# A change to a kernel

A Trainium2 kernel in raw Bass. Each change is traced through the code before it is run; then its result is given, and at the end why.

## The inputs

The reference program's inputs, by name, type and shape:

~~~text
L0_attn_x: float32 [4, 512, 128]
L0_attn_W_in: float32 [128, 512]
L0_attn_conv_w: float32 [256, 4]
L0_attn_conv_b: float32 [256]
L0_attn_W_x: float32 [256, 33]
L0_attn_dt_w: float32 [256]
L0_attn_dt_b: float32 [256]
L0_attn_A_log: float32 [256, 16]
L0_attn_D: float32 [256]
L0_attn_W_out: float32 [256, 128]
L0_ffn_Wp: float32 [128, 128]
L0_ffn_bp: float32 [128]
L0_ffn_We: float32 [8, 128, 128]
L0_ffn_be: float32 [8, 128]
L0_ffn_Vg: float32 [8, 128, 64]
L0_c: float32 [4, 128]
L0_wmod: float32 [128, 768]
~~~

## The kernel

This version passes the check below. Parts that the changes do not touch are left out, as marked.

~~~python
from contextlib import ExitStack
import numpy as np
import concourse.bass as bass
from concourse import mybir
ALU = mybir.AluOpType
ACT = mybir.ActivationFunctionType
AX = mybir.AxisListType.X
F32 = mybir.dt.float32
BF16 = mybir.dt.bfloat16
P = 128
NB = 4
T = 512
NT = T // P
DI = 256
NH = DI // P
NS = 16
KC = 4
NE = 8
RV = 64
NP3 = 3
NPART = NS * NP3 + NP3
C_AT = 64
EPS = 1e-5
SMALL = {"selE": NE, "conv_b": NH, "dt_w": NH, "dt_b": NH, "D": NH, "A_log": NH * NS, "conv_w": NH * KC, "low": 8, "sel": NS + 1, "tri": NE * NE}
EARLY = ["vec_ln1", "act_rstd1", "vec_xn1", "pe_xT", "act_hT"]
HEAD = EARLY + ["pe_x0", "pe_x1", "act_x0", "act_x1", "vec_c0", "act_t0", "vec_x0", "vec_c1", "act_t1", "vec_x1",
                "pe_ssm", "act_hi", "vec_u", "act_mid", "sp_c", "vec_parts", "pe_delta", "act_soft", "vec_soft",
                "soft_sum", "soft_add", "delta_x"]
LEAD = {"vec_ln1": -6, "act_rstd1": -5, "vec_xn1": -4, "pe_xT": -2, "act_hT": -2,
        "pe_x0": 0, "act_x0": 0, "vec_c0": 0.5, "pe_x1": 0.6, "act_x1": 0.6, "act_t0": 1, "vec_c1": 1, "pe_z0": 1,
        "vec_x0": 2, "act_t1": 2, "act_z0": 2, "vec_z0": 2, "vec_x1": 2, "pe_z1": 3, "act_z1": 3, "vec_z1": 3,
        "pe_ssm": 4, "act_hi": 4, "sp_c": 4, "vec_u": 5, "act_mid": 6, "vec_parts": 7, "pe_delta": 8, "act_soft": 8,
        "vec_soft": 9, "soft_sum": 9.5, "soft_add": 10, "delta_x": 11}
LAG = {"vec_y": 1, "pool_g": 2, "pe_wout": 5.4, "vec_x2": 5.6, "act_rstd2": 6.6, "vec_xn2": 7.4, "pe_xT2": 9, "act_h2T": 9,
       "pe_r0": 10, "act_r0": 10, "pe_r1": 11, "act_r1": 11, "pe_r2": 12, "act_r2": 12, "pe_r3": 13, "act_r3": 13,
       "vec_clamp": 14, "act_sqrt": 15, "vec_gate1": 16, "act_gexp": 17, "vec_gate2": 18, "pe_wT": 20, "act_wT": 20,
       "pe_o": 21}
for _e in range(NE):
    LAG |= {f"pe_b{_e}": 21 + _e, f"vec_h{_e}": 21 + _e}
    if _e >= 2:
        LAG[f"pe_a{_e - 2}"] = 21 + _e
LAG |= {f"pe_a{NE - 2}": 29, f"pe_a{NE - 1}": 30, "vec_out": 31, "pool_out": 31, "sp_out": 31}
FIT = [0.95, 0.75, 0.48]
SETUP = {"pe_z0": 0, "pe_z1": 0, "act_z0": 0, "vec_z0": 0, "act_z1": 0, "vec_z1": 0, "pe_gate0": 4, "pe_gate1": 4, "vec_gates": 5, "pool_wog": 6, "pe_V0": 8, "pe_V1": 8, "vec_V": 9}
def plan():
    steps = [[] for _ in range(NB * NS)]
    for name, n in SETUP.items():
        steps[n].append((name, 0))
    for q in range(NB - 1):
        fit = FIT[q]
        for name, n in LAG.items():
            steps[NS * (q + 1) + int(n * fit)].append((name, q))
    for q in range(1, NB):
        for name, n in LEAD.items():
            steps[max(NS * (q - 1) + int(n), 0)].append((name, q))
    order = [("modulate", 0)] + [(name, 0) for name in HEAD] + [("first", 0)]
    for s, pieces in enumerate(steps):
        order += [("scan", s), *pieces]
    return order + [("last", 0)] + [(name, NB - 1) for name in LAG]
C_AHEAD = 4
AHEAD = 3
BEHIND = 3
NG = 3
W9_AT = 32
def bank_plan(order, shared_banks):
    uses, turn = {}, []
    for name, q in order:
        if name in shared_banks:
            count, sem, per, first = shared_banks[name]
            for i in range(count):
                k = len(turn)
                before = turn[k - NG] if k >= NG else None
                uses.setdefault((name, q), []).append((k % NG, before))
                turn.append((sem, per * q + first + i))
    return uses
def adaln_mamba_experts(nc, x, W_in, smalls, W_x, W_out, We_Wp, be_bp, VgT, cT, wmod, eye, C_dram, out):
    order = plan()
    with ExitStack() as ctx:
        def sb(name, shape, dt=F32):
            return ctx.enter_context(nc.sbuf_tensor(name, shape, dt))
        def ps(name, shape):
            return ctx.enter_context(nc.psum_tensor(name, shape, F32))
        ND, NX, NHB, NPB, NC, NW = 4, 4, 4, 4, 5, 3
        def sem(name):
            return ctx.enter_context(nc.semaphore(name))
# ... lines 86 to 89 left out
        (c_in, wm_in, ident_in, small_in, win_in, wx_in, wo_in, v_in, w9_in, b9_in) = map(sem, (
            "c_in", "wm_in", "ident_in", "small_in", "win_in", "wx_in", "wo_in", "v_in", "w9_in",
            "b9_in"))
# ... lines 93 to 103 left out
            "xT_done", "hT_ready", "x_done", "z_done", "xin_ready", "tap_done", "conv_done",
            "xth_ready", "xconv_ready", "zth_ready", "zgate_ready"))
        (ssm_done, C_rows_ready, C_stored, hi_ready, rest_ready, mid_ready, parts_ready, delta_done,
         dabs_ready, softin_half, softin_ready, dexp_ready, dw1_ready, dcor_ready, dlog_ready,
         dsum_ready, delta_ready, dx_ready) = map(sem, (
            "ssm_done", "C_rows_ready", "C_stored", "hi_ready", "rest_ready", "mid_ready",
            "parts_ready", "delta_done", "dabs_ready", "softin_half", "softin_ready", "dexp_ready",
            "dw1_ready", "dcor_ready", "dlog_ready", "dsum_ready", "delta_ready", "dx_ready"))
        (Bps_ready, dA_half, dA_ready, dBx_ready, scan_done, prod_ready, nsum_done) = map(sem, (
            "Bps_ready", "dA_half", "dA_ready", "dBx_ready", "scan_done", "prod_ready",
            "nsum_done"))
        (y_ready, yg_ready, wout_done, x2_ready, xT2_done, h2T_ready) = map(sem, (
            "y_ready", "yg_ready", "wout_done", "x2_ready", "xT2_done", "h2T_ready"))
# ... lines 117 to 122 left out
            "gs_ready", "gr_ready", "rw_ready", "msk_ready", "keep_ready", "fw_ready", "sw_ready",
            "swz_ready", "rsw_ready", "w_ready", "w_hi_ready", "w_part0", "w_rest_ready",
            "w_mid_ready", "w_part1", "w_parts_ready", "wT_done", "wTp_ready", "wT_ready"))
        (o_start, b_done, wh_ready, a_done, acc_ready, out_ready, stored) = map(sem, (
            "o_start", "b_done", "wh_ready", "a_done", "acc_ready", "out_ready", "stored"))
        normT_done = [xT_done, xT2_done]
        shared_banks = {
            "pe_xT": (1, hT_ready, 1, 1), "pe_x0": (1, conv_done, 2, 1), "pe_x1": (1, conv_done, 2, 2),
            "pe_z0": (1, zgate_ready, 2, 1), "pe_z1": (1, zgate_ready, 2, 2), "pe_ssm": (1, rest_ready, 1, 1),
            "pe_delta": (1, softin_ready, 1, 1), "pe_wout": (1, x2_ready, 1, 1), "pe_xT2": (1, h2T_ready, 1, 1),
            "pe_wT": (1, wT_ready, 1, 1), **{f"pe_b{e}": (1, wh_ready, NE, e + 1) for e in range(NE)},
            "pe_gate0": (1, gates_read, 2, 1), "pe_gate1": (1, gates_read, 2, 2),
            "pe_V0": (1, M_ready, 2, 1), "pe_V1": (1, M_ready, 2, 2),
# ... lines 136 to 138 left out
        Win = sb("Win", [P, 2 * DI])
# ... lines 140 to 144 left out
        convb, dtw, dtb, Dsk = (part_of[k] for k in ("conv_b", "dt_w", "dt_b", "D"))
# ... lines 146 to 153 left out
        A = sb("A", [P, NH, NS])
        Wo = sb("Wo", [P, NH, P])
        Wog = sb("Wog", [P, NB, NH, P])
        W9 = sb("W9", [P, (NE + 1) * P])
        b9 = sb("b9", [W9_AT + NE + 1, P])
        V = sb("V", [RV, NE, P])
        M = sb("M", [P, NE, P])
        c_sb = sb("c_sb", [P, NB])
        c_th = sb("c_th", [P, NB])
# ... lines 163 to 166 left out
        mod1 = sb("mod1", [P, 4, NB])
# ... lines 168 to 174 left out
        lnv = sb("lnv", [P, 2, NT])
        rstd = sb("rstd", [P, 2, NT])
        xn = sb("xn", [P, 2, NT, P])
        hT = sb("hT", [P, T])
        h2T = sb("h2T", [P, NB, T])
        xch = sb("xch", [P, NH, T])
        th = sb("th", [P, NH, T])
        xconv = sb("xconv", [P, 2, NH, T])
# ... lines 183 to 186 left out
        dexp = sb("dexp", [P, NH, T])
        drel = sb("drel", [P, NH, T])
        dlog = sb("dlog", [P, NH, T])
        dw1 = sb("dw1", [P, NH, T])
        delta = sb("delta", [P, 2, NH, T])
        dx = sb("dx", [P, 2, NH, T])
# ... lines 193 to 225 left out
        wT9_all = sb("wT9_all", [P, T])
        wT9 = wT9_all[0:W9_AT + NE + 1, :]
        wh = sb("wh", [P, NW, T])
        graw = wT9_all
        acc = sb("acc", [P, NT, P])
        gsgn = acc[:, :, :].rearrange("p j o -> p (j o)")
        Bps = [ps(f"Bps{i}", [P, T]) for i in range(2)]
        Yps = ps("Yps", [P, NH, T])
        Ops = ps("Ops", [P, T])
        G = [ps(f"G{i}", [P, T]) for i in range(NG)]
# ... lines 236 to 248 left out
        def _(sp):
            for dst, src, landed in loads:
                sp.dma_start(dst, src).then_inc(landed, 16)
            def load_C(s):
                sp.wait_ge(C_stored, 16 * (s // NS + 1))
                if s >= NC:
                    sp.wait_ge(prod_ready, s - NC + 1)
                sp.dma_start(C_sb[:, s % NC], C_dram[s // NS, s % NS].partition_broadcast(P)
                             ).then_inc(C_in[s % NC], 16)
            for name, q in order:
                if name == "sp_c":
                    sp.wait_ge(C_rows_ready, q + 1)
                    sp.dma_start(C_dram[q], C_rows).then_inc(C_stored, 16)
                elif name == "first":
                    for s in range(C_AHEAD):
                        load_C(s)
                elif name == "scan":
                    if q + C_AHEAD <= last_s:
                        load_C(q + C_AHEAD)
                elif name == "sp_out":
                    sp.wait_ge(out_ready, q + 1)
                    sp.dma_start(out[q].rearrange("(j p) i -> p j i", p=P), x_sb[:, q]).then_inc(stored, 16)
            sp.wait_ge(stored, 16 * NB)
        def soft_sum(eng, q):
            eng.wait_ge(dcor_ready, q + 1)
            eng.wait_ge(dlog_ready, q + 1)
            eng.tensor_tensor(dlog[:, :, :], dlog[:, :, :], dw1[:, :, :], ALU.subtract).then_inc(dsum_ready, 1)
        def soft_add(eng, q):
            eng.wait_ge(dsum_ready, q + 1)
            eng.wait_ge(softin_ready, q + 1)
            if q >= 2:
                eng.wait_ge(dA_ready, NS * (q - 1))
            eng.tensor_tensor(delta[:, q % 2], dlog[:, :, :], drel[:, :, :], ALU.add).then_inc(delta_ready, 1)
        def delta_x(eng, q):
            eng.wait_ge(delta_ready, q + 1)
            eng.wait_ge(xconv_ready, 2 * (q + 1))
            if q >= 2:
                eng.wait_ge(dBx_ready, NS * (q - 1))
            eng.tensor_tensor(dx[:, q % 2], delta[:, q % 2], xconv[:, q % 2], ALU.mult).then_inc(dx_ready, 1)
        @block.gpsimd
        def _(pool):
            pool.memset(w41[:, :, :], 0.0).then_inc(w41_clear, 1)
            pool.wait_ge(w41_clear, 1)
            pool.memset(w41[:, :, W9_AT + NE:], 1.0).then_inc(w41_one, 1)
            for i in range(ND):
                pool.memset(dA[:, i, :, 0:1], 0.0).then_inc(reset_ready, 1)
            pool.wait_ge(small_in, 16)
            pool.tensor_copy(sel[:, :], selc).then_inc(sel_ready, 1)
            pool.tensor_copy(selE[:, :], part_of["selE"]).then_inc(sel_ready, 1)
            pool.wait_ge(wo_in, 16)
            pool.tensor_scalar(Wo[:, :, :], Wo[:, :, :], 0.5, 1.0, ALU.mult, ALU.mult).then_inc(Woh_ready, 1)
            for name, q in order:
                if name == "scan":
                    s = q
                    pool.wait_ge(scan_done, s + 1)
                    pool.wait_ge(C_in[s % NC], 16 * (s // NC + 1))
                    if s >= NPB:
                        pool.wait_ge(nsum_done, s - NPB + 1)
                    pool.tensor_tensor(prod[:, s % NPB], hs[:, s % NHB],
                                       C_sb[:, s % NC].unsqueeze(1).to_broadcast([P, NH, T]),
                                       ALU.mult).then_inc(prod_ready, 1)
                elif name == "pool_wog":
                    pool.wait_ge(gates_ready, 2)
                    pool.wait_ge(Woh_ready, 1)
                    for b in range(NB):
                        pool.tensor_tensor(Wog[:, b], Wo[:, :, :],
                                           gate[:, b, 0].unsqueeze(1).to_broadcast([P, NH, P]),
                                           ALU.mult).then_inc(Wog_ready, 1)
                elif name == "soft_sum" and q > 0:
                    soft_sum(pool, q)
                elif name == "soft_add" and q > 0:
                    soft_add(pool, q)
                elif name == "delta_x" and q > 0:
                    delta_x(pool, q)
                elif name == "pool_g":
                    pool.wait_ge(y_ready, 2 * (q + 1))
                    pool.wait_ge(zgate_ready, 2 * (q + 1))
                    if q > 0:
                        pool.wait_ge(wout_done, q)
                    pool.tensor_tensor(y2[:, :, :], y2[:, :, :], zz[:, q % 2], ALU.mult).then_inc(yg_ready, 1)
                elif name == "pool_out":
                    pool.wait_ge(acc_ready, q + 1)
                    pool.tensor_tensor(x_sb[:, q], acc[:, :, :], x_sb[:, q], ALU.add).then_inc(out_ready, 1)
        @block.scalar
        def _(act):
            act.preload_act_table_set("natural_log_exp_and_others")
            act.wait_ge(c_in, 16)
            act.activation(c_th[:, :], c_sb[:, :], ACT.Exp, scale=-1.0).then_inc(cth_ready, 1)
            act.wait_ge(small_in, 16)
            act.activation(convbh[:, :], convb[:, :], ACT.Copy, scale=0.5).then_inc(convbh_ready, 1)
            act.activation(Ae[:, :, :], Al[:, :, :], ACT.Exp).then_inc(Ae_ready, 1)
            def exps(s):
                q, n = divmod(s, NS)
                act.wait_ge(delta_ready, q + 1)
                act.wait_ge(A_ready, 1)
                act.wait_ge(reset_ready, ND)
                if s >= ND:
                    act.wait_ge(scan_done, s - ND + 1)
                for h in range(NH):
                    act.activation(dA[:, s % ND, h, 1:T], delta[:, q % 2, h, 1:T], ACT.Exp,
                                   scale=A[:, h, n:n + 1]).then_inc(dA_half if h == 0 else dA_ready, 1)
            def rstd_of(which, q):
                act.wait_ge(stats_ready[which], NT * (q + 1))
                if q > 0:
                    act.wait_ge(rstd_ready[which], q)
                act.activation(lnv[:, which], mv[:, which, :, 1], ACT.Ln, bias=low[:, 2:3]).then_inc(lnv_ready[which], 1)
                act.wait_ge(lnv_ready[which], q + 1)
                if q > 0:
                    act.wait_ge(xn_ready[which], NT * q)
                act.activation(rstd[:, which], lnv[:, which], ACT.Exp, scale=-0.5).then_inc(rstd_ready[which], 1)
            for name, q in order:
                g = banks.get(("pe_" + name[4:], q)) if name.startswith("act_") else None
# ... lines 361 to 366 left out
                elif name == "modulate":
                    act.wait_ge(mod_done, 1)
                    act.copy(mod[:, :, :], Yps[:, 0, 0:16].rearrange("p (k b) -> p k b", k=4)).then_inc(mod_ready, 1)
                    act.activation(mod1[:, :, :], Yps[:, 0, 0:16].rearrange("p (k b) -> p k b", k=4), ACT.Identity,
                                   bias=1.0).then_inc(mod_ready, 1)
                elif name == "act_rstd1":
                    rstd_of(0, q)
                elif name == "act_rstd2":
                    rstd_of(1, q)
                elif name == "act_hT":
                    g = banks[("pe_xT", q)]
                    act.wait_ge(xT_done, q + 1)
                    act.wait_ge(mod_ready, 2)
                    if q > 0:
                        act.wait_ge(x_done, 2 * q)
                        act.wait_ge(z_done, 2 * q)
                    act.activation(hT[:, :], G[g[0][0]][:, :], ACT.Identity, scale=mod1[:, 1, q:q + 1],
                                   bias=mod[:, 0, q:q + 1]).then_inc(hT_ready, 1)
                elif name == "act_h2T":
                    g = banks[("pe_xT2", q)]
                    act.wait_ge(xT2_done, q + 1)
                    act.activation(h2T[:, q], G[g[0][0]][:, :], ACT.Identity, scale=mod1[:, 3, q:q + 1],
                                   bias=mod[:, 2, q:q + 1]).then_inc(h2T_ready, 1)
                elif name in ("act_x0", "act_x1"):
                    h = int(name[-1])
                    k = 2 * q + h
                    act.wait_ge(x_done, k + 1)
                    act.wait_ge(taps_ready, 1)
                    act.wait_ge(convbh_ready, 1)
# ... lines 396 to 424 left out
                elif name == "act_mid":
                    act.wait_ge(rest_ready, q + 1)
                    if q > 0:
                        act.wait_ge(parts_ready, q)
                    act.copy(mid[0:NPART, :], rest).then_inc(mid_ready, 1)
                elif name == "act_soft":
                    g = G[banks[("pe_delta", q)][0][0]]
                    act.wait_ge(delta_done, q + 1)
                    if q > 0:
                        act.wait_ge(dcor_ready, q)
                    for h in range(NH):
                        act.activation(dexp[:, h], g[:, :], ACT.Abs, scale=dtw[:, h:h + 1],
                                       bias=dtb[:, h:h + 1]).then_inc(dabs_ready, 1)
                    if q > 0:
                        act.wait_ge(delta_ready, q)
                    for h in range(NH):
                        act.activation(drel[:, h], g[:, :], ACT.Relu, scale=dtw[:, h:h + 1], bias=dtb[:, h:h + 1]
                                       ).then_inc(softin_half if h == 0 else softin_ready, 1)
                    act.wait_ge(dabs_ready, 2 * (q + 1))
                    act.activation(dexp[:, :, :], dexp[:, :, :], ACT.Exp, scale=-1.0).then_inc(dexp_ready, 1)
                    act.wait_ge(dexp_ready, q + 1)
                    if q > 0:
                        act.wait_ge(delta_ready, q)
                    act.activation(dlog[:, :, :], dexp[:, :, :], ACT.Ln, bias=1.0).then_inc(dlog_ready, 1)
                elif name[:5] == "act_r":
                    j = int(name[-1])
                    for i in range(2):
# ... lines 452 to 455 left out
                        for e in range(4):
                            act.activation(G[g[i][0]][:, e * P:(e + 1) * P], G[g[i][0]][:, e * P:(e + 1) * P], ACT.Square,
                                           accum_out=r2[:, q, j, 4 * i + e:4 * i + e + 1]
                                           ).then_inc(sq_some if e < 3 else sq_done, 1)
                elif name == "act_sqrt":
                    act.wait_ge(clamp_ready, q + 1)
# ... lines 462 to 468 left out
                elif name == "act_gexp":
                    act.wait_ge(gd_ready, q + 1)
                    if q > 0:
                        act.wait_ge(rw_ready, q)
                    act.activation(ge[:, :, :], gd[:, :, :], ACT.Exp).then_inc(ge_ready, 1)
                elif name == "act_wT":
                    g = G[g[0][0]]
                    act.wait_ge(wT_done, q + 1)
                    if q > 0:
                        act.wait_ge(b_done, NE * q)
                        act.wait_ge(o_start, q)
                    act.copy(wTp[:, :], g[0:NP3 * NE, :]).then_inc(wTp_ready, 1)
                    act.copy(wT9[W9_AT:, :], g[W9_AT:W9_AT + NE + 1, :]).then_inc(wT_ready, 1)
        @block.vector
        def _(vec):
            vec.wait_ge(c_in, 16)
            vec.wait_ge(cth_ready, 1)
            vec.tensor_scalar(c_h[:, :], c_th[:, :], 1.0, None, ALU.add).then_inc(ch_ready, 1)
            vec.wait_ge(ch_ready, 1)
            vec.reciprocal(c_th[:, :], c_h[:, :]).then_inc(csig_ready, 1)
            vec.wait_ge(csig_ready, 1)
            vec.tensor_tensor(c_s[:, :], c_th[:, :], c_sb[:, :], ALU.mult).then_inc(cs_ready, 1)
            vec.wait_ge(small_in, 16)
            vec.tensor_scalar(taps[:, :, :], conv_w, 0.5, None, ALU.mult).then_inc(taps_ready, 1)
            vec.wait_ge(Ae_ready, 1)
            vec.tensor_scalar(A[:, :, :], Ae[:, :, :], -1.0, None, ALU.mult).then_inc(A_ready, 1)
            def dbx(s):
                q = s // NS
                vec.wait_ge(Bps_ready, s + 1)
                vec.wait_ge(dx_ready, q + 1)
                if s >= NX:
                    vec.wait_ge(scan_done, s - NX + 1)
                vec.tensor_tensor(dBx[:, s % NX], dx[:, q % 2], Bps[s % 2][:, :].unsqueeze(1).to_broadcast([P, NH, T]),
                                  ALU.mult).then_inc(dBx_ready, 1)
            def stats_of(which, q, src):
                if q > 0:
                    vec.wait_ge(bn_ready[which], NT * q)
                    vec.wait_ge(stats_ready[which], NT * q)
                for j in range(NT):
                    vec.bn_stats(stats[:, which, j], src[:, q, j]).then_inc(bn_ready[which], 1)
                if q > 0:
                    vec.wait_ge(rstd_ready[which], q)
                    vec.wait_ge(xn_ready[which], NT * q)
                for j in range(NT):
                    vec.wait_ge(bn_ready[which], NT * q + j + 1)
                    vec.bn_aggr(mv[:, which, j], stats[:, which, j]).then_inc(stats_ready[which], 1)
            def norm_of(which, q, src):
                vec.wait_ge(rstd_ready[which], q + 1)
                vec.wait_ge(stats_ready[which], NT * (q + 1))
                if q > 0:
                    vec.wait_ge(normT_done[which], q)
                for j in range(NT):
                    vec.tensor_scalar(xn[:, which, j], src[:, q, j], mv[:, which, j, 0:1], rstd[:, which, j:j + 1],
                                      ALU.subtract, ALU.mult).then_inc(xn_ready[which], 1)
            for name, q in order:
# ... lines 524 to 545 left out
                elif name in ("vec_c0", "vec_c1"):
# ... lines 547 to 550 left out
                    for i in range(1, KC):
                        if k > 0 or i > 1:
                            vec.wait_ge(tap_done, 2 * k + i - 1)
                        vec.scalar_tensor_tensor(xch[:, h, i:], g[:, :T - i], taps[:, h, KC - 1 - i:KC - i],
                                                 xch[:, h, i:], ALU.mult, ALU.add
                                                 ).then_inc(tap_done if i < KC - 1 else conv_done, 1)
                elif name in ("vec_x0", "vec_x1"):
                    h = int(name[-1])
                    k = 2 * q + h
                    vec.wait_ge(xth_ready, k + 1)
                    if q >= 2:
                        vec.wait_ge(y_ready, 2 * (q - 1))
                        vec.wait_ge(dx_ready, q - 1)
                    vec.scalar_tensor_tensor(xconv[:, q % 2, h], th[:, h], 1.0, xch[:, h], ALU.add,
                                             ALU.mult).then_inc(xconv_ready, 1)
                elif name in ("vec_z0", "vec_z1"):
                    h = int(name[-1])
# ... lines 568 to 574 left out
                elif name == "vec_u":
                    g = banks[("pe_ssm", q)]
                    vec.wait_ge(hi_ready, q + 1)
                    if q > 0:
                        vec.wait_ge(mid_ready, q)
                        vec.wait_ge(parts_ready, q)
                    vec.scalar_tensor_tensor(rest, hi[0:NPART, :], low[0:NPART, 0:1],
                                             G[g[0][0]][0:NPART, :], ALU.mult, ALU.add).then_inc(rest_ready, 1)
                elif name == "vec_parts":
                    vec.wait_ge(mid_ready, q + 1)
                    if q >= 2:
                        vec.wait_ge(Bps_ready, NS * (q - 1))
                        vec.wait_ge(delta_done, q - 1)
                    vec.scalar_tensor_tensor(parts[0:NPART, q % 2], mid[0:NPART, :], low[0:NPART, 1:2],
                                             rest, ALU.mult, ALU.add).then_inc(parts_ready, 1)
                elif name == "vec_soft":
                    vec.wait_ge(dexp_ready, q + 1)
                    if q > 0:
                        vec.wait_ge(dsum_ready, q)
                    vec.tensor_scalar(dw1[:, :, :], dexp[:, :, :], 1.0, None, ALU.add).then_inc(dw1_ready, 1)
                    vec.wait_ge(dw1_ready, q + 1)
                    vec.scalar_tensor_tensor(dw1[:, :, :].rearrange("p h t -> p (h t)"),
                                             dw1[:, :, :].rearrange("p h t -> p (h t)"), -1.0,
                                             dexp[:, :, :].rearrange("p h t -> p (h t)"), ALU.add, ALU.subtract
                                             ).then_inc(dcor_ready, 1)
                elif name == "soft_sum" and q == 0:
                    soft_sum(vec, q)
                elif name == "soft_add" and q == 0:
                    soft_add(vec, q)
                elif name == "delta_x" and q == 0:
                    delta_x(vec, q)
                elif name == "vec_gates":
                    for i in range(2):
                        b = banks[(f"pe_gate{i}", 0)][0][0]
# ... lines 609 to 612 left out
                        vec.wait_ge(gates_read, i + 1)
                        vec.tensor_scalar(gsgn, graw[:, :], 0.0, 2.0, ALU.is_ge, ALU.mult).then_inc(gsgn_twice, 1)
                        vec.wait_ge(gsgn_twice, i + 1)
                        vec.tensor_scalar(gsgn, gsgn, -1.0, None, ALU.add).then_inc(gsgn_ready, 1)
# ... lines 617 to 737 left out
        def _(pe):
            def shared(name, q, i=0):
                bank, before = banks[(name, q)][i]
                if before is not None:
                    pe.wait_ge(*before)
                return G[bank]
            def bcast_B(s):
                q, n = divmod(s, NS)
                pe.wait_ge(parts_ready, q + 1)
                pe.wait_ge(sel_ready, 2)
                if s >= 2:
                    pe.wait_ge(dBx_ready, s - 1)
                pe.matmul(Bps[s % 2][:, :], sel[0:NPART, n:n + 1].to_broadcast([NPART, P]), parts[0:NPART, q % 2], start=True, stop=True
                          ).then_inc(Bps_ready, 1)
            def nsum(s):
                q, n = divmod(s, NS)
                pe.wait_ge(prod_ready, s + 1)
                if n == 0:
                    pe.wait_ge(mod_ready, 2)
                    if q > 0:
                        pe.wait_ge(y_ready, 2 * q)
                for h in range(NH):
                    mm = pe.matmul(Yps[:, h], ident[:, :], prod[:, s % NPB, h], start=(n == 0), stop=(n == NS - 1))
                mm.then_inc(nsum_done, 1)
# ... lines 762 to 767 left out
            for name, q in order:
# ... lines 769 to 785 left out
                elif name == "pe_xT2":
                    g = shared(name, q)
                    pe.wait_ge(xn_ready[1], NT * (q + 1))
                    for j in range(NT):
                        mm = pe.transpose(g[:, j * P:(j + 1) * P], xn[:, 1, j], ident[:, :])
                    mm.then_inc(xT2_done, 1)
                elif name in ("pe_x0", "pe_x1"):
                    h = int(name[-1])
                    g = shared(name, q)
                    pe.wait_ge(hT_ready, q + 1)
                    pe.wait_ge(win_in, 16)
                    pe.matmul(g[:, :], Win[:, h * P:(h + 1) * P], hT[:, :], start=True, stop=True).then_inc(x_done, 1)
                elif name in ("pe_z0", "pe_z1"):
                    h = int(name[-1])
                    g = shared(name, q)
                    pe.matmul(g[:, :], Win[:, DI + h * P:DI + (h + 1) * P], hT[:, :], start=True, stop=True
                              ).then_inc(z_done, 1)
                elif name == "pe_ssm":
                    g = shared(name, q)
                    pe.wait_ge(wx_in, 16)
                    pe.wait_ge(xconv_ready, 2 * (q + 1))
                    for h in range(NH):
                        mm = pe.matmul(g[0:C_AT + NS, :], Wx[:, h], xconv[:, q % 2, h], start=(h == 0), stop=(h == NH - 1))
                    mm.then_inc(ssm_done, 1)
                elif name == "pe_delta":
                    g = shared(name, q)
# ... lines 812 to 848 left out
                elif name == "pe_wT":
# ... lines 850 to 853 left out
                    for j in range(NT):
                        mm = pe.transpose(g[0:W9_AT + NE + 1, j * P:(j + 1) * P], w41[:, j], ident[:, :])
                    mm.then_inc(wT_done, 1)
                elif name == "pe_o":
                    pe.wait_ge(w9_in, 16)
                    pe.wait_ge(b9_in, 16)
                    pe.wait_ge(wT_ready, q + 1)
                    pe.wait_ge(h2T_ready, q + 1)
                    if q > 0:
                        pe.wait_ge(acc_ready, q)
                    for j in range(NT):
                        pe.matmul(Ops[:, j * P:(j + 1) * P], h2T[:, q, j * P:(j + 1) * P], W9[:, NE * P:],
                                  start=(j == 0), stop=False, skip_group_check=True)
                        mm = pe.matmul(Ops[:, j * P:(j + 1) * P], wT9[W9_AT:, j * P:(j + 1) * P], b9[W9_AT:, :],
                                       start=False, stop=False, skip_group_check=True)
                    mm.then_inc(o_start, 1)
                elif name[:4] == "pe_b":
                    e = int(name[-1])
                    g = shared(name, q)
                    pe.wait_ge(wTp_ready, q + 1)
                    pe.matmul(g[:, :], selE[0:NP3 * NE, e:e + 1].to_broadcast([NP3 * NE, P]), wTp[:, :], start=True,
                              stop=True).then_inc(b_done, 1)
                elif name[:4] == "pe_a":
                    e = int(name[-1])
                    pe.wait_ge(wh_ready, NE * q + e + 1)
                    for j in range(NT):
                        mm = pe.matmul(Ops[:, j * P:(j + 1) * P], wh[:, (NE * q + e) % NW, j * P:(j + 1) * P], W9[:, e * P:(e + 1) * P],
                                       start=False, stop=(e == NE - 1), skip_group_check=True)
                    mm.then_inc(a_done, 1)
def kernel(L0_attn_x, L0_attn_W_in, L0_attn_conv_w, L0_attn_conv_b, L0_attn_W_x, L0_attn_dt_w, L0_attn_dt_b,
# ... lines 884 to 886 left out
    def halves(a):
        return a.reshape(NH, P).T
# ... lines 889 to 926 left out
    for name, a in arrays.items():
        a = np.ascontiguousarray(a)
        ins["in_" + name] = a
        args.append(nc.dram_tensor("in_" + name, a.shape, mybir.dt.from_np(a.dtype), kind="ExternalInput").ap())
    out = nc.dram_tensor("out", (NB, T, P), F32, kind="ExternalOutput").ap()
    C_dram = nc.dram_tensor("C_dram", (NB, NS, T), F32, kind="Internal").ap()
# ... lines 933 to 935 left out
~~~

## The check

Each version is built for the chip and then run in the instruction-level simulator with its race detector on. The run must end, and the outputs must be finite and agree with the reference within bounds. A version can fail by a data race, a semaphore race, a deadlock, NaN or inf, wrong values, a read of memory that it has not written, or a refusal by the build. The simulator fills memory that was never written with NaN and refuses most reads of bytes that still belong to an earlier tile.

## Change 1, to the kernel above

~~~diff
--- before.py
+++ after.py
@@ -23,25 +23,31 @@
 EPS = 1e-5
 SMALL = {"selE": NE, "conv_b": NH, "dt_w": NH, "dt_b": NH, "D": NH, "A_log": NH * NS, "conv_w": NH * KC, "low": 8, "sel": NS + 1, "tri": NE * NE}
 EARLY = ["vec_ln1", "act_rstd1", "vec_xn1", "pe_xT", "act_hT"]
-HEAD = EARLY + ["pe_x0", "pe_x1", "act_x0", "act_x1", "vec_c0", "act_t0", "vec_x0", "vec_c1", "act_t1", "vec_x1",
-                "pe_ssm", "act_hi", "vec_u", "act_mid", "sp_c", "vec_parts", "pe_delta", "act_soft", "vec_soft",
-                "soft_sum", "soft_add", "delta_x"]
+HEAD = [(name, 0) for name in EARLY] + [("vec_ln1", 1), ("pe_x0", 0), ("pe_x1", 0), ("act_rstd1", 1), ("vec_xn1", 1)] + [
+    (name, 0) for name in (
+        "act_x0", "vec_c0", "act_x1", "act_t0", "vec_x0", "vec_c1", "act_t1", "vec_x1",
+        "pe_z0", "pe_ssm", "pe_z1", "act_z0", "vec_z0", "act_z1", "vec_z1", "act_hi", "vec_u", "act_mid", "sp_c")] + [
+    ("pe_xT", 1), ("act_hT", 1)] + [
+    (name, 0) for name in (
+        "vec_parts", "pe_delta", "act_soft0", "act_soft1", "vec_soft0", "soft_sum0", "soft_add0", "delta_x0",
+        "vec_soft1", "soft_sum1", "soft_add1", "delta_x1")] + [("first", 0)]
 LEAD = {"vec_ln1": -6, "act_rstd1": -5, "vec_xn1": -4, "pe_xT": -2, "act_hT": -2,
         "pe_x0": 0, "act_x0": 0, "vec_c0": 0.5, "pe_x1": 0.6, "act_x1": 0.6, "act_t0": 1, "vec_c1": 1, "pe_z0": 1,
         "vec_x0": 2, "act_t1": 2, "act_z0": 2, "vec_z0": 2, "vec_x1": 2, "pe_z1": 3, "act_z1": 3, "vec_z1": 3,
-        "pe_ssm": 4, "act_hi": 4, "sp_c": 4, "vec_u": 5, "act_mid": 6, "vec_parts": 7, "pe_delta": 8, "act_soft": 8,
-        "vec_soft": 9, "soft_sum": 9.5, "soft_add": 10, "delta_x": 11}
+        "pe_ssm": 4, "act_hi": 4, "sp_c": 4, "vec_u": 5, "act_mid": 6, "vec_parts": 7, "pe_delta": 8, "act_soft0": 8,
+        "act_soft1": 8, "vec_soft0": 9, "vec_soft1": 9, "soft_sum0": 9.5, "soft_add0": 9.5, "soft_sum1": 10,
+        "soft_add1": 10, "delta_x0": 11, "delta_x1": 11}
 LAG = {"vec_y": 1, "pool_g": 2, "pe_wout": 5.4, "vec_x2": 5.6, "act_rstd2": 6.6, "vec_xn2": 7.4, "pe_xT2": 9, "act_h2T": 9,
        "pe_r0": 10, "act_r0": 10, "pe_r1": 11, "act_r1": 11, "pe_r2": 12, "act_r2": 12, "pe_r3": 13, "act_r3": 13,
-       "vec_clamp": 14, "act_sqrt": 15, "vec_gate1": 16, "act_gexp": 17, "vec_gate2": 18, "pe_wT": 20, "act_wT": 20,
-       "pe_o": 21}
+       "pe_o": 20, "vec_clamp": 14, "act_sqrt": 15, "vec_gate1": 16, "act_gexp": 17, "vec_gate2": 18, "pe_wT": 20,
+       "act_wT": 20, "pe_bias": 21}
 for _e in range(NE):
     LAG |= {f"pe_b{_e}": 21 + _e, f"vec_h{_e}": 21 + _e}
     if _e >= 2:
         LAG[f"pe_a{_e - 2}"] = 21 + _e
 LAG |= {f"pe_a{NE - 2}": 29, f"pe_a{NE - 1}": 30, "vec_out": 31, "pool_out": 31, "sp_out": 31}
 FIT = [0.95, 0.75, 0.48]
-SETUP = {"pe_z0": 0, "pe_z1": 0, "act_z0": 0, "vec_z0": 0, "act_z1": 0, "vec_z1": 0, "pe_gate0": 4, "pe_gate1": 4, "vec_gates": 5, "pool_wog": 6, "pe_V0": 8, "pe_V1": 8, "vec_V": 9}
+SETUP = {"pe_gate0": 5, "pe_gate1": 5, "vec_gates": 5, "pool_wog": 6, "pe_V0": 7, "pe_V1": 7, "vec_V": 7}
 def plan():
     steps = [[] for _ in range(NB * NS)]
     for name, n in SETUP.items():
@@ -52,8 +58,9 @@
             steps[NS * (q + 1) + int(n * fit)].append((name, q))
     for q in range(1, NB):
         for name, n in LEAD.items():
-            steps[max(NS * (q - 1) + int(n), 0)].append((name, q))
-    order = [("modulate", 0)] + [(name, 0) for name in HEAD] + [("first", 0)]
+            if (name, q) not in HEAD:
+                steps[NS * (q - 1) + int(n)].append((name, q))
+    order = [("modulate", 0)] + HEAD
     for s, pieces in enumerate(steps):
         order += [("scan", s), *pieces]
     return order + [("last", 0)] + [(name, NB - 1) for name in LAG]
@@ -104,10 +111,10 @@
             "xT_done", "hT_ready", "x_done", "z_done", "xin_ready", "tap_done", "conv_done",
             "xth_ready", "xconv_ready", "zth_ready", "zgate_ready"))
         (ssm_done, C_rows_ready, C_stored, hi_ready, rest_ready, mid_ready, parts_ready, delta_done,
-         dabs_ready, softin_half, softin_ready, dexp_ready, dw1_ready, dcor_ready, dlog_ready,
+         dabs_ready, softin_ready, dexp_ready, dw1_ready, dcor_ready, dlog_ready,
          dsum_ready, delta_ready, dx_ready) = map(sem, (
             "ssm_done", "C_rows_ready", "C_stored", "hi_ready", "rest_ready", "mid_ready",
-            "parts_ready", "delta_done", "dabs_ready", "softin_half", "softin_ready", "dexp_ready",
+            "parts_ready", "delta_done", "dabs_ready", "softin_ready", "dexp_ready",
             "dw1_ready", "dcor_ready", "dlog_ready", "dsum_ready", "delta_ready", "dx_ready"))
         (Bps_ready, dA_half, dA_ready, dBx_ready, scan_done, prod_ready, nsum_done) = map(sem, (
             "Bps_ready", "dA_half", "dA_ready", "dBx_ready", "scan_done", "prod_ready",
@@ -123,13 +130,13 @@
             "gs_ready", "gr_ready", "rw_ready", "msk_ready", "keep_ready", "fw_ready", "sw_ready",
             "swz_ready", "rsw_ready", "w_ready", "w_hi_ready", "w_part0", "w_rest_ready",
             "w_mid_ready", "w_part1", "w_parts_ready", "wT_done", "wTp_ready", "wT_ready"))
-        (o_start, b_done, wh_ready, a_done, acc_ready, out_ready, stored) = map(sem, (
-            "o_start", "b_done", "wh_ready", "a_done", "acc_ready", "out_ready", "stored"))
+        (bias_done, b_done, wh_ready, a_done, acc_ready, out_ready, stored) = map(sem, (
+            "bias_done", "b_done", "wh_ready", "a_done", "acc_ready", "out_ready", "stored"))
         normT_done = [xT_done, xT2_done]
         shared_banks = {
             "pe_xT": (1, hT_ready, 1, 1), "pe_x0": (1, conv_done, 2, 1), "pe_x1": (1, conv_done, 2, 2),
             "pe_z0": (1, zgate_ready, 2, 1), "pe_z1": (1, zgate_ready, 2, 2), "pe_ssm": (1, rest_ready, 1, 1),
-            "pe_delta": (1, softin_ready, 1, 1), "pe_wout": (1, x2_ready, 1, 1), "pe_xT2": (1, h2T_ready, 1, 1),
+            "pe_delta": (1, softin_ready, 2, 2), "pe_wout": (1, x2_ready, 1, 1), "pe_xT2": (1, h2T_ready, 1, 1),
             "pe_wT": (1, wT_ready, 1, 1), **{f"pe_b{e}": (1, wh_ready, NE, e + 1) for e in range(NE)},
             "pe_gate0": (1, gates_read, 2, 1), "pe_gate1": (1, gates_read, 2, 2),
             "pe_V0": (1, M_ready, 2, 1), "pe_V1": (1, M_ready, 2, 2),
@@ -156,7 +163,6 @@
         Wog = sb("Wog", [P, NB, NH, P])
         W9 = sb("W9", [P, (NE + 1) * P])
         b9 = sb("b9", [W9_AT + NE + 1, P])
-        V = sb("V", [RV, NE, P])
         M = sb("M", [P, NE, P])
         c_sb = sb("c_sb", [P, NB])
         c_th = sb("c_th", [P, NB])
@@ -175,7 +181,7 @@
         lnv = sb("lnv", [P, 2, NT])
         rstd = sb("rstd", [P, 2, NT])
         xn = sb("xn", [P, 2, NT, P])
-        hT = sb("hT", [P, T])
+        hT = sb("hT", [P, 2, T])
         h2T = sb("h2T", [P, NB, T])
         xch = sb("xch", [P, NH, T])
         th = sb("th", [P, NH, T])
@@ -226,6 +232,7 @@
         wT9_all = sb("wT9_all", [P, T])
         wT9 = wT9_all[0:W9_AT + NE + 1, :]
         wh = sb("wh", [P, NW, T])
+        V = wh[0:RV, 0:NE * P // T].rearrange("r w (e i) -> r (w e) i", i=P)
         graw = wT9_all
         acc = sb("acc", [P, NT, P])
         gsgn = acc[:, :, :].rearrange("p j o -> p (j o)")
@@ -269,22 +276,25 @@
                     sp.wait_ge(out_ready, q + 1)
                     sp.dma_start(out[q].rearrange("(j p) i -> p j i", p=P), x_sb[:, q]).then_inc(stored, 16)
             sp.wait_ge(stored, 16 * NB)
-        def soft_sum(eng, q):
-            eng.wait_ge(dcor_ready, q + 1)
-            eng.wait_ge(dlog_ready, q + 1)
-            eng.tensor_tensor(dlog[:, :, :], dlog[:, :, :], dw1[:, :, :], ALU.subtract).then_inc(dsum_ready, 1)
-        def soft_add(eng, q):
-            eng.wait_ge(dsum_ready, q + 1)
-            eng.wait_ge(softin_ready, q + 1)
+        def soft_sum(eng, q, h):
+            k = NH * q + h
+            eng.wait_ge(dcor_ready, k + 1)
+            eng.wait_ge(dlog_ready, k + 1)
+            eng.tensor_tensor(dlog[:, h], dlog[:, h], dw1[:, h], ALU.subtract).then_inc(dsum_ready, 1)
+        def soft_add(eng, q, h):
+            k = NH * q + h
+            eng.wait_ge(dsum_ready, k + 1)
+            eng.wait_ge(softin_ready, k + 1)
             if q >= 2:
                 eng.wait_ge(dA_ready, NS * (q - 1))
-            eng.tensor_tensor(delta[:, q % 2], dlog[:, :, :], drel[:, :, :], ALU.add).then_inc(delta_ready, 1)
-        def delta_x(eng, q):
-            eng.wait_ge(delta_ready, q + 1)
-            eng.wait_ge(xconv_ready, 2 * (q + 1))
+            eng.tensor_tensor(delta[:, q % 2, h], dlog[:, h], drel[:, h], ALU.add).then_inc(delta_ready, 1)
+        def delta_x(eng, q, h):
+            k = NH * q + h
+            eng.wait_ge(delta_ready, k + 1)
+            eng.wait_ge(xconv_ready, k + 1)
             if q >= 2:
                 eng.wait_ge(dBx_ready, NS * (q - 1))
-            eng.tensor_tensor(dx[:, q % 2], delta[:, q % 2], xconv[:, q % 2], ALU.mult).then_inc(dx_ready, 1)
+            eng.tensor_tensor(dx[:, q % 2, h], delta[:, q % 2, h], xconv[:, q % 2, h], ALU.mult).then_inc(dx_ready, 1)
         @block.gpsimd
         def _(pool):
             pool.memset(w41[:, :, :], 0.0).then_inc(w41_clear, 1)
@@ -314,12 +324,12 @@
                         pool.tensor_tensor(Wog[:, b], Wo[:, :, :],
                                            gate[:, b, 0].unsqueeze(1).to_broadcast([P, NH, P]),
                                            ALU.mult).then_inc(Wog_ready, 1)
-                elif name == "soft_sum" and q > 0:
-                    soft_sum(pool, q)
-                elif name == "soft_add" and q > 0:
-                    soft_add(pool, q)
-                elif name == "delta_x" and q > 0:
-                    delta_x(pool, q)
+                elif name[:-1] == "soft_sum" and q > 0:
+                    soft_sum(pool, q, int(name[-1]))
+                elif name[:-1] == "soft_add" and q > 0:
+                    soft_add(pool, q, int(name[-1]))
+                elif name[:-1] == "delta_x" and q > 0:
+                    delta_x(pool, q, int(name[-1]))
                 elif name == "pool_g":
                     pool.wait_ge(y_ready, 2 * (q + 1))
                     pool.wait_ge(zgate_ready, 2 * (q + 1))
@@ -339,12 +349,12 @@
             act.activation(Ae[:, :, :], Al[:, :, :], ACT.Exp).then_inc(Ae_ready, 1)
             def exps(s):
                 q, n = divmod(s, NS)
-                act.wait_ge(delta_ready, q + 1)
                 act.wait_ge(A_ready, 1)
                 act.wait_ge(reset_ready, ND)
                 if s >= ND:
                     act.wait_ge(scan_done, s - ND + 1)
                 for h in range(NH):
+                    act.wait_ge(delta_ready, NH * q + h + 1)
                     act.activation(dA[:, s % ND, h, 1:T], delta[:, q % 2, h, 1:T], ACT.Exp,
                                    scale=A[:, h, n:n + 1]).then_inc(dA_half if h == 0 else dA_ready, 1)
             def rstd_of(which, q):
@@ -377,10 +387,10 @@
                     g = banks[("pe_xT", q)]
                     act.wait_ge(xT_done, q + 1)
                     act.wait_ge(mod_ready, 2)
-                    if q > 0:
-                        act.wait_ge(x_done, 2 * q)
-                        act.wait_ge(z_done, 2 * q)
-                    act.activation(hT[:, :], G[g[0][0]][:, :], ACT.Identity, scale=mod1[:, 1, q:q + 1],
+                    if q >= 2:
+                        act.wait_ge(x_done, 2 * (q - 1))
+                        act.wait_ge(z_done, 2 * (q - 1))
+                    act.activation(hT[:, q % 2], G[g[0][0]][:, :], ACT.Identity, scale=mod1[:, 1, q:q + 1],
                                    bias=mod[:, 0, q:q + 1]).then_inc(hT_ready, 1)
                 elif name == "act_h2T":
                     g = banks[("pe_xT2", q)]
@@ -427,25 +437,23 @@
                     if q > 0:
                         act.wait_ge(parts_ready, q)
                     act.copy(mid[0:NPART, :], rest).then_inc(mid_ready, 1)
-                elif name == "act_soft":
+                elif name in ("act_soft0", "act_soft1"):
+                    h = int(name[-1])
+                    k = NH * q + h
                     g = G[banks[("pe_delta", q)][0][0]]
                     act.wait_ge(delta_done, q + 1)
                     if q > 0:
-                        act.wait_ge(dcor_ready, q)
-                    for h in range(NH):
-                        act.activation(dexp[:, h], g[:, :], ACT.Abs, scale=dtw[:, h:h + 1],
-                                       bias=dtb[:, h:h + 1]).then_inc(dabs_ready, 1)
-                    if q > 0:
-                        act.wait_ge(delta_ready, q)
-                    for h in range(NH):
-                        act.activation(drel[:, h], g[:, :], ACT.Relu, scale=dtw[:, h:h + 1], bias=dtb[:, h:h + 1]
-                                       ).then_inc(softin_half if h == 0 else softin_ready, 1)
-                    act.wait_ge(dabs_ready, 2 * (q + 1))
-                    act.activation(dexp[:, :, :], dexp[:, :, :], ACT.Exp, scale=-1.0).then_inc(dexp_ready, 1)
-                    act.wait_ge(dexp_ready, q + 1)
-                    if q > 0:
-                        act.wait_ge(delta_ready, q)
-                    act.activation(dlog[:, :, :], dexp[:, :, :], ACT.Ln, bias=1.0).then_inc(dlog_ready, 1)
+                        act.wait_ge(dcor_ready, k + 1 - NH)
+                    act.activation(dexp[:, h], g[:, :], ACT.Abs, scale=dtw[:, h:h + 1],
+                                   bias=dtb[:, h:h + 1]).then_inc(dabs_ready, 1)
+                    act.wait_ge(dabs_ready, k + 1)
+                    act.activation(dexp[:, h], dexp[:, h], ACT.Exp, scale=-1.0).then_inc(dexp_ready, 1)
+                    if q > 0:
+                        act.wait_ge(delta_ready, k + 1 - NH)
+                    act.activation(drel[:, h], g[:, :], ACT.Relu, scale=dtw[:, h:h + 1], bias=dtb[:, h:h + 1]
+                                   ).then_inc(softin_ready, 1)
+                    act.wait_ge(dexp_ready, k + 1)
+                    act.activation(dlog[:, h], dexp[:, h], ACT.Ln, bias=1.0).then_inc(dlog_ready, 1)
                 elif name[:5] == "act_r":
                     j = int(name[-1])
                     for i in range(2):
@@ -476,7 +484,7 @@
                     act.wait_ge(wT_done, q + 1)
                     if q > 0:
                         act.wait_ge(b_done, NE * q)
-                        act.wait_ge(o_start, q)
+                        act.wait_ge(bias_done, q)
                     act.copy(wTp[:, :], g[0:NP3 * NE, :]).then_inc(wTp_ready, 1)
                     act.copy(wT9[W9_AT:, :], g[W9_AT:W9_AT + NE + 1, :]).then_inc(wT_ready, 1)
         @block.vector
@@ -495,7 +503,7 @@
             def dbx(s):
                 q = s // NS
                 vec.wait_ge(Bps_ready, s + 1)
-                vec.wait_ge(dx_ready, q + 1)
+                vec.wait_ge(dx_ready, NH * (q + 1))
                 if s >= NX:
                     vec.wait_ge(scan_done, s - NX + 1)
                 vec.tensor_tensor(dBx[:, s % NX], dx[:, q % 2], Bps[s % 2][:, :].unsqueeze(1).to_broadcast([P, NH, T]),
@@ -560,7 +568,7 @@
                     vec.wait_ge(xth_ready, k + 1)
                     if q >= 2:
                         vec.wait_ge(y_ready, 2 * (q - 1))
-                        vec.wait_ge(dx_ready, q - 1)
+                        vec.wait_ge(dx_ready, NH * (q - 1))
                     vec.scalar_tensor_tensor(xconv[:, q % 2, h], th[:, h], 1.0, xch[:, h], ALU.add,
                                              ALU.mult).then_inc(xconv_ready, 1)
                 elif name in ("vec_z0", "vec_z1"):
@@ -587,22 +595,22 @@
                         vec.wait_ge(delta_done, q - 1)
                     vec.scalar_tensor_tensor(parts[0:NPART, q % 2], mid[0:NPART, :], low[0:NPART, 1:2],
                                              rest, ALU.mult, ALU.add).then_inc(parts_ready, 1)
-                elif name == "vec_soft":
-                    vec.wait_ge(dexp_ready, q + 1)
-                    if q > 0:
-                        vec.wait_ge(dsum_ready, q)
-                    vec.tensor_scalar(dw1[:, :, :], dexp[:, :, :], 1.0, None, ALU.add).then_inc(dw1_ready, 1)
-                    vec.wait_ge(dw1_ready, q + 1)
-                    vec.scalar_tensor_tensor(dw1[:, :, :].rearrange("p h t -> p (h t)"),
-                                             dw1[:, :, :].rearrange("p h t -> p (h t)"), -1.0,
-                                             dexp[:, :, :].rearrange("p h t -> p (h t)"), ALU.add, ALU.subtract
+                elif name in ("vec_soft0", "vec_soft1"):
+                    h = int(name[-1])
+                    k = NH * q + h
+                    vec.wait_ge(dexp_ready, k + 1)
+                    if q > 0:
+                        vec.wait_ge(dsum_ready, k + 1 - NH)
+                    vec.tensor_scalar(dw1[:, h], dexp[:, h], 1.0, None, ALU.add).then_inc(dw1_ready, 1)
+                    vec.wait_ge(dw1_ready, k + 1)
+                    vec.scalar_tensor_tensor(dw1[:, h], dw1[:, h], -1.0, dexp[:, h], ALU.add, ALU.subtract
                                              ).then_inc(dcor_ready, 1)
-                elif name == "soft_sum" and q == 0:
-                    soft_sum(vec, q)
-                elif name == "soft_add" and q == 0:
-                    soft_add(vec, q)
-                elif name == "delta_x" and q == 0:
-                    delta_x(vec, q)
+                elif name[:-1] == "soft_sum" and q == 0:
+                    soft_sum(vec, q, int(name[-1]))
+                elif name[:-1] == "soft_add" and q == 0:
+                    soft_add(vec, q, int(name[-1]))
+                elif name[:-1] == "delta_x" and q == 0:
+                    delta_x(vec, q, int(name[-1]))
                 elif name == "vec_gates":
                     for i in range(2):
                         b = banks[(f"pe_gate{i}", 0)][0][0]
@@ -794,11 +802,11 @@
                     g = shared(name, q)
                     pe.wait_ge(hT_ready, q + 1)
                     pe.wait_ge(win_in, 16)
-                    pe.matmul(g[:, :], Win[:, h * P:(h + 1) * P], hT[:, :], start=True, stop=True).then_inc(x_done, 1)
+                    pe.matmul(g[:, :], Win[:, h * P:(h + 1) * P], hT[:, q % 2], start=True, stop=True).then_inc(x_done, 1)
                 elif name in ("pe_z0", "pe_z1"):
                     h = int(name[-1])
                     g = shared(name, q)
-                    pe.matmul(g[:, :], Win[:, DI + h * P:DI + (h + 1) * P], hT[:, :], start=True, stop=True
+                    pe.matmul(g[:, :], Win[:, DI + h * P:DI + (h + 1) * P], hT[:, q % 2], start=True, stop=True
                               ).then_inc(z_done, 1)
                 elif name == "pe_ssm":
                     g = shared(name, q)
@@ -856,17 +864,19 @@
                     mm.then_inc(wT_done, 1)
                 elif name == "pe_o":
                     pe.wait_ge(w9_in, 16)
-                    pe.wait_ge(b9_in, 16)
-                    pe.wait_ge(wT_ready, q + 1)
                     pe.wait_ge(h2T_ready, q + 1)
                     if q > 0:
                         pe.wait_ge(acc_ready, q)
                     for j in range(NT):
                         pe.matmul(Ops[:, j * P:(j + 1) * P], h2T[:, q, j * P:(j + 1) * P], W9[:, NE * P:],
                                   start=(j == 0), stop=False, skip_group_check=True)
+                elif name == "pe_bias":
+                    pe.wait_ge(b9_in, 16)
+                    pe.wait_ge(wT_ready, q + 1)
+                    for j in range(NT):
                         mm = pe.matmul(Ops[:, j * P:(j + 1) * P], wT9[W9_AT:, j * P:(j + 1) * P], b9[W9_AT:, :],
                                        start=False, stop=False, skip_group_check=True)
-                    mm.then_inc(o_start, 1)
+                    mm.then_inc(bias_done, 1)
                 elif name[:4] == "pe_b":
                     e = int(name[-1])
                     g = shared(name, q)
~~~

### Trace

**Step 1, hunks in order.**
- HEAD becomes (name, q) pairs. The `pe_z*` group and five q=1 pieces move in, and soft pieces split per half. LEAD gets the split names; LAG moves `pe_o` to 20 and adds `pe_bias` at 21. SETUP loses the z pieces and shifts gates and V.
- `plan` skips LEAD pieces already in HEAD and drops the `max(...,0)`.
- `softin_half` is gone and `o_start` becomes `bias_done`. The `pe_delta` release becomes (softin_ready, 2, 2).
- V becomes a view of `wh`; hT gets two slots.
- The soft chain (dexp, drel, dlog, dw1, delta, dx) runs per half, with counts k = NH*q+h.
- `exps` waits per half; `act_hT` guards two batches back; `dbx` and `vec_x` counts are scaled by NH.
- `pe_o` is split in two.

**Step 2, plan indices.** Does a negative LEAD index land at the end of the list? For q=1 the entries below 0 are vec_ln1, act_rstd1, vec_xn1, pe_xT and act_hT, and all five are in HEAD, so `if (name, q) not in HEAD` skips them. For q=2 the lowest is 16-6=10. Every piece is emitted once.

**Step 3, bank turns.** NG=3. Turns: 0 pe_xT q0 (G0), 1 pe_x0 (G1), 2 pe_x1 (G2), 3 pe_z0 (G0, hT_ready 1), 4 pe_ssm (G1, conv_done 1), 5 pe_z1 (G2, conv_done 2), 6 pe_xT q1 (G0, zgate_ready 1), 7 pe_delta (G1, rest_ready 1). Can PE stall for ever? pe_ssm needs xconv_ready 2, from vec_x1, which precedes vec_z0 on Vector. pe_xT q1 needs vec_z0, which needs act_z0 and pe_z0, both earlier in their queues. act_hT q1 stands before act_soft0 and needs only pe_xT q1, and so does not hold back pe_delta. pe_delta also needs parts, from vec_parts after act_mid, earlier in HEAD. No cycle.

Then: 8 pe_x0 q1 (G2, zgate 2), 9 pe_x1 (G0, hT_ready 2), 10 pe_z0 (G1, softin 2), 11 pe_z1 (G2, conv 3), 12 pe_ssm (G0, conv 4), 13 gate0 (G1, zgate 3), 14 gate1 (G2, zgate 4), 15 V0 (G0, rest 2), 16 V1 (G1, gates_read 1), 17 pe_delta q1 (G2, gates_read 2). V0 at step 7 waits for vec_u q1 at step 5, which stands behind vec_gates in step 5, whose matmuls are at PE step 5. All sources come earlier.

**Step 4, early q=1 normalisation.** On Vector: ln1 q0, xn1 q0, ln1 q1, xn1 q1. `stats_of(0,1)` waits rstd_ready 1 and xn_ready 4, met by q0. `rstd_of(0,1)` waits stats_ready 8, from vec_ln1 q1. `norm_of(0,1)` waits xT_done 1, met by pe_xT q0. mv, rstd and xn are thus not overwritten under a reader. The wait for x_sb[:,1] lies in lines left out (partly left out: kernel).

**Step 5, hT.** act_hT q1 writes slot 1, which has no earlier reader. For q=2 slot 0 is rewritten after x_done 2 and z_done 2, all four matmuls of q0. For q=3 the values are 4 and 4, q1's matmuls. Reads use `hT[:, q % 2]`. pe_z* has no hT wait but follows pe_x* of the same q on PE, which waited hT_ready q+1 and win_in. That closes.

**Step 6, soft chain, k by hand.** For k=0 and 1 there are no reuse waits. For k=2 (q=1,h=0), Abs writes dexp[0] after dcor_ready 1, the last Vector reader of that half. Relu writes drel[0] after delta_ready 1, soft_add(0,0); Ln writes dlog[0] behind the same wait. dw1[0] is rewritten after dsum_ready 1, the reader soft_sum(0,0). For k=7: dcor 6, delta 6, dsum 6, each k=5, same half. In-engine reads wait dabs k+1, dexp k+1 and dw1 k+1. The operands are plain [128,512] SBUF halves, except that Abs and Relu read a PSUM bank as before.

Is the bank released early with softin_ready 2q+2? The second half's Abs is confirmed by dabs before its Exp, and its Relu raises the count to 2q+2. The value is met only after all four reads of G.

**Step 7, delta, dx and mixed incrementers.** delta_ready, dsum_ready and dx_ready are raised by Vector for q=0 and by Pool later. Could Pool's increment satisfy a q=0 wait? Pool soft_sum(1,0) needs dcor_ready 3, from Vector's vec_soft0 q1 at step 9. Before that Vector itself waited dsum 2 (soft_add1), delta 2 (delta_x1) and dx 2 (`dbx(0)`, `NH * (q + 1)`). Vector's counts 1 and 2 are therefore already met when Pool adds 3. Within Pool the order is sum0, add0, sum1, add1, x0, x1, so each count keeps h0 before h1.

`delta_x` waits xconv_ready k+1; vec_x0 then vec_x1 increment in that order. The q=2 writes keep dA_ready 16 and dBx_ready 16. `vec_x` at q=2 waits dx_ready 2, all of q0. `exps` reads half h only after delta_ready 2q+h+1.

**Step 8, soft progress.** act_soft0/1 q1 at step 8 need delta 1 and 2, done in HEAD. vec_soft0/1 both precede Pool's q1 work and for reuse need only dsum 1 and 2, Vector's own. At q=2, k=4 and 5, Vector needs dsum 3 and 4 from Pool's step 9–10 work, while it stands at step 25. No cycle.

**Step 9, pe_o and pe_bias.** Does pe_bias fall into `name[:4] == "pe_b"`? The `elif name == "pe_bias"` branch stands earlier, so no. With fits, pe_o lands at 35, 47 and 57; vec_out q0 and q1 at 45 and 55, before the acc_ready waits of the next batch; q2's vec_out is at 62, before the tail. At step 35 the order is pe_o, pe_wT, act_wT, pe_bias, by dict order. pe_bias keeps b9_in and wT_ready; pe_o keeps w9_in, h2T_ready and acc_ready.

Accumulation: j=0 with start clears the bits of the whole Ops bank, as the Trainium skill's PSUM page states; j=1..3 find clear bits and overwrite. The four bias matmuls then find set bits and add. No second start occurs before pe_a. act_wT rewrites wT9 after bias_done q, which only the last bias matmul raises, and MATMULs complete in program order by the TensorE page.

**Step 10, V on wh.** NE*P//T = 2, so V is wh[0:64, 0:2], [64, 2, 512] to [64, 8, 128]; strides 512 and 4×128 merge exactly. Is a V byte overwritten before its reader? The first wh write is vec_h0 q0 at step 35; it needs b_done, raised by a PE matmul behind both pe_V at step 7. vec_V on the same Vector queue also consumes their results earlier. The view is made after `wh`; the load list follows at line 236 on (left out). SBUF falls by 4 KiB and rises by 2 KiB per partition.

**Step 11, remaining names.** Hidden uses of softin_half, o_start, dx_ready or act_z scratch cannot be seen: partly left out. graw and gsgn are used at step 5, long before act_wT at 35 and vec_out at 45.

**Step 12, weighing.** No printed line leads to a fault. The riskiest new access is vec_h0's write to wh over V, closed by Vector's earlier vec_V and by b_done behind pe_V. The second is the mixed delta_ready count, closed by Vector's waits before dcor 3. The forecast is that the version passes; what remains uncertain is the left-out z and load lines.

Verdict before the run: it passes the check (chance of passing: 84 in 100).

### Result

The version passed the check.

## Why change 1 passed

A near version deadlocked:

~~~text
DeadlockException: Deadlock detected!
simulate(): machine quiescent with 5 timeline(s) still parked — deadlock:
  Core 0: DVE waits for PE, PE waits for DVE.
  Core 0: DVE is stuck at I-1708 (EventSemaphore, just before kernel.py:509): Bps_ready (Sem181) is 4 and must be >= 5. PE I-2895 (Matmult, kernel.py:758) would add 1, but comes 3 instructions after I-2890, where PE is stuck; 59 more instructions would add to it.
  Core 0: PE is stuck at I-2890 (EventSemaphore, just before kernel.py:805): gates_read (Sem147) is 0 and must be >= 1. DVE I-1714 (TensorCopy, kernel.py:620) would add 1, but comes 4 instructions after I-1708, where DVE is stuck; 1 more instruction would add to it.
[cut]
~~~

From that version to this one:

~~~diff
--- before.py
+++ after.py
@@ -40,5 +40,5 @@
 LAG = {"vec_y": 1, "pool_g": 2, "pe_wout": 5.4, "vec_x2": 5.6, "act_rstd2": 6.6, "vec_xn2": 7.4, "pe_xT2": 9, "act_h2T": 9,
        "pe_r0": 10, "act_r0": 10, "pe_r1": 11, "act_r1": 11, "pe_r2": 12, "act_r2": 12, "pe_r3": 13, "act_r3": 13,
-       "pe_o": 14, "vec_clamp": 14, "act_sqrt": 15, "vec_gate1": 16, "act_gexp": 17, "vec_gate2": 18, "pe_wT": 20,
+       "pe_o": 20, "vec_clamp": 14, "act_sqrt": 15, "vec_gate1": 16, "act_gexp": 17, "vec_gate2": 18, "pe_wT": 20,
        "act_wT": 20, "pe_bias": 21}
 for _e in range(NE):
@@ -48,5 +48,5 @@
 LAG |= {f"pe_a{NE - 2}": 29, f"pe_a{NE - 1}": 30, "vec_out": 31, "pool_out": 31, "sp_out": 31}
 FIT = [0.95, 0.75, 0.48]
-SETUP = {"pe_gate0": 0, "pe_gate1": 0, "vec_gates": 1, "pool_wog": 2, "pe_V0": 3, "pe_V1": 3, "vec_V": 4}
+SETUP = {"pe_gate0": 5, "pe_gate1": 5, "vec_gates": 5, "pool_wog": 6, "pe_V0": 7, "pe_V1": 7, "vec_V": 7}
 def plan():
     steps = [[] for _ in range(NB * NS)]
~~~

The place most easily broken is the shared-bank rotation around the gate matmuls. A bank's next PE user waits for the earlier user's reader, so that reader must stand early enough on its own queue, for the gates Vector's. This line keeps it right: `"pe_gate0": 5, "pe_gate1": 5, "vec_gates": 5`. The gates take turns 13 (G1) and 14 (G2). Their successors are `pe_V1`, turn 16 at step 7, and `pe_delta` of q=1, turn 17 at step 8. Both come after `vec_gates`.

The near version had `"pe_gate0": 0, "pe_gate1": 0, "vec_gates": 1`. The gates then took turns 8 and 9, and `pe_x0` and `pe_x1` of q=1 turns 10 and 11, all in step 0. `pe_x1` at turn 11 inherits G2 from `pe_gate0`, so it needs gates_read 1. That is PE's parked wait, `gates_read (Sem147) is 0 and must be >= 1`. The TensorCopy that would raise it lies behind Vector's wait for Bps_ready 5, the broadcast for `dbx(4)`. With `AHEAD = 3` this is likely issued in scan 1, before `vec_gates`; Vector's scan lines are left out. That broadcast's matmul, I-2895, sits behind PE's wait. The rule is in the code: `before = turn[k - NG]`. The `pe_o` move does not figure in this message.

On a chip. No chip run of this version is shown, and a pass in the simulator leaves that open.

The trace in hindsight. The forecast was right. Step 3 decided it: its turns recount correctly, including `16 V1 (G1, gates_read 1)` and `17 pe_delta q1 (G2, gates_read 2)`, and "All sources come earlier" holds. Of the turns after HEAD it spelled out only V0's wait, and it never set Vector's `dbx` look-ahead wait against PE's queue, which is the other half of the near version's cycle. Step 12 ranked the V view of `wh` and the mixed delta_ready count as riskiest; the near failure was elsewhere. Steps 4 and 11 rested partly on left-out lines, and step 10's load list was unseen. The pass settles for the simulator the doubts about hidden uses of `softin_half` and `o_start`, and about the left-out z and load lines.

To carry over. When pieces that share rotating PSUM banks move in a static schedule, recount the turns and check that each bank's reader precedes, on its own queue, any wait on PE work issued after the bank's next user.
